# Channel attention block followed by a dynamically gated depthwise convolution

A Trainium2 kernel in raw Bass, and a series of changes to it. Each change is traced through the code, then its result is given.

The kernel handles eight samples of 96 channels by 256 x 256 in a software pipeline: `pipeline` runs a first step, a loop and a last step, and a loop step overlaps the row transposes and lag products of sample a with the attention, value path and dynamic convolution of sample a - 1. SP loads image rows into `xc` for the lag products and into the three `xp` buffers for the value path, while the pool engine sets up constants in buffers, reloads x1 and stores the output. PE transposes rows through bank[0] and bank[1], accumulates lag products in three PSUM banks, and shares bank[2] to bank[4] among a step's remaining matmuls. ACT and DVE split the transposed rows into high and low halves; ACT also empties the value and x1 banks, and DVE applies most of the depthwise taps. Explicit counting semaphores, such as v_kept, x1_copied, v_tap and row_lo, are what orders the engines.

## The inputs

The reference program's inputs, by name, type and shape:

~~~text
x: float32 [8, 96, 256, 256]
L0_conv_qkv_w: float32 [288, 96, 1, 1]
L0_conv_qkv_dw_w: float32 [288, 1, 3, 3]
L0_conv_proj_w: float32 [96, 96, 1, 1]
L1_conv_w1: float32 [24, 96]
L1_conv_gamma: float32 [24]
L1_conv_beta: float32 [24]
L1_conv_running_mean: float32 [24]
L1_conv_running_var: float32 [24]
L1_conv_w2: float32 [864, 24]
L1_conv_b2: float32 [864]
L1_conv_bias: float32 [96]
~~~

## The kernel

This version passes the check below. Parts that the changes do not touch are left out, as marked.

~~~python
from contextlib import ExitStack
import numpy as np
import concourse.bass as bass
from concourse import mybir
B, C, H, W = 8, 96, 256, 256
HEADS = 6
HD = C // HEADS
GN_GROUPS = 32
CPG = C // GN_GROUPS
RED = 24
K1 = C + 1
K2 = K1 + 1
QK = 2 * C
GN_EPS = 1e-5
BN_EPS = 1e-5
NORM_EPS = 1e-12
TAPS = 9
WP = W + 4
WB = W + 2
U = 8
NU = H // U
RING = 16
LAG = 6
LAGS = [(0, dy) for dy in range(3)] + [(dx, dy) for dx in (1, 2) for dy in range(-2, 3)]
NL = len(LAGS)
LAG_W = 5 * K2
LAG_HALF = 3 * K2
V_TAPS = (1, 2, 3, 5, 6, 7, 8)
Y_TAPS = tuple(range(1, TAPS))
CG = 4
BL = 128 // CG
NG = C // CG
NV = TAPS + 2
NP = NV + 2
PAIRS = H // 2
UP = U // 2
EDGES = [(i, n) for i in range(2) for n in range(3)] + [(i, n) for i in (2, 3) for n in range(2)]
EP = (W + 2) // 3
A_ROWS = 16
UK, U_ROWS = 6, 16
U_TURNS = NU // UK
U_AT = [(0, 3), (3, 6), (6, 8), (8, 11), (11, 14), (14, 16)]
D_ROWS = 16
GK, G_ROWS = 8, 48
G_TURNS = NG // GK
G_EACH = G_ROWS // GK
T1_AT = A_ROWS
D_AT = T1_AT + U_TURNS * U_ROWS
T2_AT = D_AT + D_ROWS
assert T2_AT + G_TURNS * G_ROWS == H and NU == U_TURNS * UK + 2 and RING == 2 * U
V_OPS = {3: "rvvrvvrvvv", 2: "rvvvrvvvv"}
Y_OPS = "ryyryryyryryry"
Y_OPS_FIRST = "rryyryyryryyry"
assert all(o.count("r") == n and o.count("v") == len(V_TAPS) for n, o in V_OPS.items())
assert all(o.count("r") == G_EACH and o.count("y") == len(Y_TAPS) for o in (Y_OPS, Y_OPS_FIRST))
COLS = {}
_at = 0
# ... lines 58 to 61 left out
NCONST = _at
def constants():
    t = np.zeros((128, NCONST), np.float32)
    def part(name):
        a, b = COLS[name]
        return t[:, a:b]
# ... lines 68 to 77 left out
PE_ATT = (["means0", "folded", "folded_vT", "folded_v"] + [f"lag_w{j}" for j in range(7)]
          + [f"lag_qk{d}" for d in range(NL)] + [f"ring{j}" for j in range(10)]
          + ["ring_qk", "dots_t", "logits", "attn_proj", "middle"])
DVE_ATT = (["lags0", "sums0", "lag0", "squares0", "sumsq0", "mean0", "meansq0", "var0", "vareps0", "rstd0", "fold_diag0",
# ... lines 82 to 85 left out
ACT_ATT = (["lags1", "lags2", "edges", "std0", "folded_vT", "folded_v"] + [f"lag_w{j}" for j in range(7)]
           + [f"ring{j}" for j in range(10)] + ["norm", "exp"])
PE_DYN = ["means1", "hidden", "dynamic", "spread"]
DVE_DYN = ["sums1", "mean1", "meansq1", "var1", "vareps1", "rstd1", "channel1", "pooled", "dyn_b2", "taps1",
           "taps1_res", "col_mean", "col_bias", "columns", "taps_spread", "edge_means"]
ACT_DYN = ["std1", "gate"]
def at(steps, name):
    return steps.index(name) + 1
def build(nc, x, qkv_wT, dw_t, lag_t, dw_rep, dw_v, proj_wT, w1T, bn, w2T, b2, bias, const, ends, out):
    f32 = mybir.dt.float32
    f32r = mybir.dt.float32r
    ALU = mybir.AluOpType
    ACT = mybir.ActivationFunctionType
    AX = mybir.AxisListType.X
    x1_dram = nc.dram_tensor("x1", [B, C * H + 2, W], f32, kind="Internal").ap()
    coef_dram = nc.dram_tensor("coef", [C, NL, 2 * QK], f32, kind="Internal").ap()
    N_PA, N_DA, N_AA = len(PE_ATT), len(DVE_ATT), len(ACT_ATT)
    N_PD, N_DD, N_AD = len(PE_DYN), len(DVE_DYN), len(ACT_DYN)
    with ExitStack() as ctx:
        def sb(name, shape, dt=f32):
            return ctx.enter_context(nc.sbuf_tensor(name, shape, dt))
        def sem(name):
            return ctx.enter_context(nc.semaphore(name))
        xc = [sb(f"lag_x_{n}", [K1, U, WP]) for n in "ab"]
        xt_hi = sb("xt_hi", [128, RING, 4, K2], f32r)
        xt_lo = sb("xt_lo", [128, RING, 4, K2], f32r)
        xp = [sb(f"conv_x_{n}", [K1, U + 1, W]) for n in "abc"]
        vb = [sb(f"v_rows_{n}", [C, U + 2, WB]) for n in "ab"]
        va = sb("v_sum", [128, 2 * U * W])
        v_sum = [va[0:C, i * U * W:(i + 1) * U * W].rearrange("p (r w) -> p r w", w=W) for i in range(2)]
# ... lines 116 to 140 left out
        edge_rows = sb("edge_rows", [K1, 2, WP])
        edge_cols = sb("edge_cols", [K1, 2, H + 2])
        edge_cols_kept = sb("edge_cols_kept", [K1, 2, H + 2])
        mom_turn = sb("moments_turn", [C, 2, UK * UP])
        x1_mom = sb("x1_moments", [C, 2, PAIRS])
        dw_all = sb("dw_all", [K1, TAPS, QK])
# ... lines 147 to 150 left out
        w_fold = sb("w_fold", [K1, QK])
        v_foldT = sb("v_foldT", [K1, C])
        v_fold = sb("v_fold", [C, K1])
        out_w = sb("out_w", [C, C])
# ... lines 155 to 169 left out
        def const_(name, parts):
            a, b = COLS[name]
            return ct[0:parts, a:b]
        def ps(name):
            return ctx.enter_context(nc.psum_tensor(name, [128, 512], f32))
        acc = [ps(f"lag_acc{i}") for i in range(3)]
        bank = [ps(f"bank{i}") for i in range(5)]
        v_bank, x1_bank = (bank[2], bank[3]), (bank[4], bank[2])
        setup_loaded = sem("setup_loaded")
        setup_zeros = sem("setup_zeros")
        setup_edges = sem("setup_edges")
        setup_pe, setup_dve, setup_act = sem("setup_pe"), sem("setup_dve"), sem("setup_act")
        coef_stored, coef_loaded = sem("coef_stored"), sem("coef_loaded")
        x_loaded = [sem(f"x_loaded_{n}") for n in "ab"]
        edge_rows_loaded = sem("edge_rows_loaded")
        edges_taken = sem("edges_taken")
        row_turned = sem("row_turned")
        row_hi, row_lo = sem("row_hi"), sem("row_lo")
        lags_summed = sem("lags_summed")
        xp_loaded = [sem(f"xp_loaded_{n}") for n in "abc"]
        xp_end_loaded = sem("xp_end_loaded")
        v_ready, v_kept = sem("v_ready"), sem("v_kept")
        v_topped = sem("v_topped")
        v_halo = sem("v_halo")
        v_begun = sem("v_begun")
        v_tap = sem("v_tap")
# ... lines 196 to 203 left out
        xs_centred = sem("xs_centred")
        y_begun = sem("y_begun")
        y_tap = sem("y_tap")
        y_stored = [sem(f"y_stored_{j}") for j in range(2)]
        SETUP_DMAS = 12
        NVT, NYT = len(V_TAPS), len(Y_TAPS)
        XP_LOADS = [len(range(i, NU, 3)) for i in range(3)]
        VP = PAIRS + 1
        block = ctx.enter_context(nc.Block())
        def pipeline(eng, step):
            step(0, True, False)
            with eng.Fori(1, B) as s:
                step(s, True, True)
            step(B, False, True)
        def rows_only(eng, row):
            with eng.Fori(0, (H - T1_AT) // RING) as k:
                for r in range(RING):
                    row(T1_AT + k * RING, r)
        @block.sync
        def _(sp):
            for dst, src in ((ct[:, :], const), (w_qkvT[:, :], qkv_wT), (w_projT[:, :], proj_wT), (w_1T[:, :], w1T),
                             (w_2T[:, :, :], w2T), (b_2[:, :], b2), (b_out[:, :], bias), (v_dw[:, :], dw_v),
                             (bn_in[:, :], bn), (taps_qk[:, :], dw_t), (taps_lag, lag_t),
                             (dw_all[:, :, :], dw_rep)):
                sp.dma_start(dst, src).then_inc(setup_loaded, 16)
            sp.wait_ge(setup_loaded, 16 * SETUP_DMAS)
            for r in (0, C * H + 1):
                sp.dma_start(x1_dram[:, r, :], const_("zero", B)).then_inc(setup_edges, 16)
            sp.wait_ge(setup_dve, NL)
            sp.dma_start(coef_dram, lag_coef).then_inc(coef_stored, 16)
            sp.wait_ge(coef_stored, 16)
            sp.wait_ge(setup_zeros, 17)
            def step(s, lags_, rest):
                a, b = s, s - 1
                def lag_load(unit, c):
                    if not lags_:
                        return
                    free = a * NU if isinstance(unit, int) and unit == 0 else a * NU + unit - 1
                    sp.wait_ge(row_turned, free * U)
                    sp.wait_ge(edges_taken, free)
                    rows = x[bass.ds(a, 1), :, :, :].rearrange("b c h w -> (b c) h w")
                    sp.dma_start(xc[c % 2][0:C, :, 2:2 + W], rows[:, bass.ds(unit * U, U), :]).then_inc(
                        x_loaded[c % 2], 16)
                def conv_load(unit, c, last=False):
                    i = c % 3
                    sp.wait_ge(x1_ready, b * PAIRS if isinstance(unit, int) and unit < 3 else b * PAIRS + (unit - 2) * UP)
                    rows = x[bass.ds(b, 1), :, :, :].rearrange("b c h w -> (b c) h w")
                    n = U if last else U + 1
                    if last:
                        sp.dma_start(xp[i][0:C, U, :], ends[1:K1, :]).then_inc(xp_end_loaded, 16)
                        sp.wait_ge(xp_end_loaded, (b + 1) * 16)
                    row = K1 if last else 0
                    sp.dma_start(xp[i][C:K1, U, :], ends[row:row + 1, :]).then_inc(xp_loaded[i], 16)
                    sp.dma_start(xp[i][0:C, 0:n, :], rows[:, bass.ds(unit * U, n), :]).then_inc(
                        xp_loaded[i], 16)
                for u in range(A_ROWS // U):
                    lag_load(u, u)
                if rest:
                    sp.wait_ge(y_tap, b * NG * NYT)
                    sp.dma_start(lag_coef, coef_dram).then_inc(coef_loaded, 16)
                    for u in range(2):
                        conv_load(u, u)
                    def turn(k, last=False):
                        for c in range(UK):
                            if c % 3 == 0:
                                lag_load(T1_AT // U + k * 2 + c // 3, c // 3)
                            conv_load(k * UK + c + 2, c + 2, last and c == UK - 1)
                    with sp.Fori(0, U_TURNS - 1) as k:
                        turn(k)
                    turn(U_TURNS - 1, last=True)
                if lags_:
                    first = (D_AT if rest else T1_AT) // U
                    for u in range(2):
                        lag_load(first + u, u)
                    for i in range(2):
                        if rest:
                            sp.wait_ge(pe_att, s * N_PA)
                        sp.dma_start(edge_rows[0:C, i, 2:2 + W],
                                     x[bass.ds(a, 1), :, i * (H - 1), :].rearrange("b c w -> (b c) w")).then_inc(
                                         edge_rows_loaded, 16)
                    with sp.Fori(0, (NU - first) // 2 - 1) as k:
                        for u in range(2):
                            lag_load(first + 2 + k * 2 + u, u)
            pipeline(sp, step)
        @block.gpsimd
        def _(pool):
            n = 0
            for borders in (xc[0][:, :, :], xc[1][:, :, :], xp[0][:, :, :], xp[1][:, :, :], xp[2][:, :, :], edge_cols[:, :, :],
                            edge_rows[:, :, :], vb[0][:, :, :], vb[1][:, :, :], xt_hi[:, :, :, K1:K2].bitcast(f32),
                            xt_lo[:, :, :, K1:K2].bitcast(f32)):
                nc.gpsimd.memset(borders, 0.0).then_inc(setup_zeros, 1)
                n += 1
                pool.wait_ge(setup_zeros, n)
            for ones in (xc[0][C:K1, :, 2:2 + W], xc[1][C:K1, :, 2:2 + W], edge_rows[C:K1, :, 2:2 + W],
                         xp[0][C:K1, :, :], xp[1][C:K1, :, :], xp[2][C:K1, :, :]):
                nc.gpsimd.memset(ones, 1.0).then_inc(setup_zeros, 1)
                n += 1
                pool.wait_ge(setup_zeros, n)
            pool.wait_ge(setup_edges, 32)
            def step(s, lags_, rest):
                if not rest:
                    return
                b = s - 1
                pool.wait_ge(dve_att, b * N_DA + at(DVE_ATT, "dots_ring"))
                for column in (0, WB - 1):
                    zeros = const_("zero", 128)[:, 0:2 * (U + 2)].rearrange("p (g r) -> p g r", g=2)
                    nc.gpsimd.tensor_tensor(strips[:, :, :, column], zeros, zeros, ALU.add).then_inc(pads_zeroed, 1)
                pool.wait_ge(pads_zeroed, s * 2)
                pool.wait_ge(x1_stored, (b + 1) * NU * 16)
                def load(group, j):
                    at_row = b * ((C * H + 2) * W) + group * (CG * H * W)
                    pool.dma_start(xs[j][:, :, 1:1 + W], bass.AP(x1_dram.tensor, at_row,
                                                                 [[U * W, 128], [W, U + 2], [1, W]])).then_inc(
                                                                     xs_loaded[j], 16)
                def store(group, j, load_next):
                    pool.wait_ge(y_tap, (b * NG + group + 1) * NYT)
                    if load_next:
                        load(group + 2, j)
                    at_row = b * (C * H * W) + group * (CG * H * W)
                    pool.dma_start(bass.AP(out.tensor, at_row, [[U * W, 128], [1, U * W]]),
                                   ys[j].rearrange("p r w -> p (r w)")).then_inc(y_stored[j], 16)
                for j in range(2):
                    load(j, j)
                with pool.Fori(0, NG // 2 - 1) as k:
                    for j in range(2):
                        store(k * 2 + j, j, True)
                for j in range(2):
                    store(NG - 2 + j, j, False)
            pipeline(pool, step)
            for j in range(2):
                pool.wait_ge(y_stored[j], 16 * (NG // 2) * B)
        @block.tensor
        def _(pe):
            ident = const_("ident", K1)[:, 0:K1]
            ident_c = const_("ident", C)[:, 0:C]
            pe.wait_ge(setup_loaded, 16 * SETUP_DMAS)
            for d in range(NL):
                if d >= 5:
                    pe.wait_ge(setup_dve, d - 4)
                for half in range(2):
                    ins = nc.tensor.matmul(bank[d % 5][0:C, half * QK:(half + 1) * QK],
                                           taps_qk[:, half * C:(half + 1) * C], taps_lag[:, d, :],
                                           start=True, stop=True)
                ins.then_inc(setup_pe, 1)
            pe.wait_ge(setup_zeros, 17)
            pe.wait_ge(setup_dve, NL)
            def step(s, lags_, rest):
                a, b = s, s - 1
                def turn_row(base, r, first):
                    i = r // U % 2
                    if r % U == 0:
                        pe.wait_ge(x_loaded[i], (a * NU // 2 + base // RING + r // RING + 1) * 16
                                   if isinstance(base, int) and isinstance(a, int)
                                   else a * H + base + r // RING * 16 + 16)
                    if not (first and r < 2):
                        pe.wait_ge(row_lo, a * H + base + r - 1)
                    for p in range(4):
                        ins = nc.tensor.transpose(bank[r % 2][:, p * K2:p * K2 + K1],
                                                  xc[i][:, r % U, 2 + p:2 + p + W - 1:2], ident)
                    ins.then_inc(row_turned, 1)
                def lag_row(r, lo, hi):
                    for p in range(2):
                        for dx in range(3):
                            for left, right in ((xt_hi, xt_hi), (xt_hi, xt_lo), (xt_lo, xt_hi)):
                                first = lo
                                if dx == 0:
                                    first = max(lo, 0) if left is right else max(lo, 1)
                                base = 0 if dx == 0 else -2
                                if dx == 0 and left is xt_lo:
                                    ins = nc.tensor.matmul(acc[0][0:K1, LAG_HALF:LAG_HALF + K2],
                                                           left[:, r % RING, p, 0:K1], right[:, r % RING, p, :],
                                                           start=False, stop=False, skip_group_check=True)
                                q = first
                                while q <= hi:
                                    slot = (r + q) % RING
                                    n = min(hi - q + 1, RING - slot)
                                    ins = nc.tensor.matmul(
                                        acc[dx][0:K1, (q - base) * K2:(q - base + n) * K2],
                                        left[:, r % RING, p, 0:K1], right[:, slot:slot + n, p + dx, :],
                                        start=False, stop=False, skip_group_check=True)
                                    q += n
                    return ins
                def row(base, r):
                    if not lags_:
                        return
                    first = isinstance(base, int) and base == 0
                    turn_row(base, r, first)
                    if not first:
                        pe.wait_ge(row_lo, a * H + base + r - LAG + 3)
                        lag_row(r + RING - LAG, -2, 2)
                    elif r >= LAG:
                        pe.wait_ge(row_lo, a * H + r - LAG + 3)
                        lag_row(r - LAG, -min(r - LAG, 2), 2)
                def v_pairs(k, c):
                    unit, i = k * UK + c, c % 3
                    pe.wait_ge(xp_loaded[i], b * XP_LOADS[i] * 32 + (k * (UK // 3) + c // 3 + 1) * 32)
                    for p in range(UP):
                        if p == 0:
                            pe.wait_ge(v_kept, b * VP + unit * UP)
                            pe.wait_ge(x1_copied, b * PAIRS if isinstance(unit, int) and unit == 0
                                       else b * PAIRS + (unit - 1) * UP)
                        elif p == 1:
                            pe.wait_ge(v_kept, b * VP + 1 + unit * UP)
                        else:
                            pe.wait_ge(v_kept, b * VP + 1 + unit * UP + p - 1)
                        nc.tensor.matmul(v_bank[p % 2][0:C, :], v_foldT[:, :], xp[i][:, 1 + 2 * p:3 + 2 * p, :],
                                         start=True, stop=True).then_inc(v_ready, 1)
                def x1_pairs(unit, c, v_ahead=1):
                    for p in range(UP):
                        if p == 0:
                            pe.wait_ge(x1_copied, b * PAIRS + unit * UP)
                        elif p == 1:
                            pe.wait_ge(v_kept, b * VP + 1 + (unit + 1 + v_ahead) * UP)
                        else:
                            pe.wait_ge(x1_copied, b * PAIRS + unit * UP + p - 1)
                        o = x1_bank[p % 2][0:C, :]
                        nc.tensor.matmul(o, mid_w[:, :], xp[c % 3][:, 2 * p:2 * p + 2, :], start=True, stop=False)
                        if p == 0:
                            pe.wait_ge(v_tap, (b * NU + unit + 1) * NVT)
                        nc.tensor.matmul(o, out_w[:, :], v_sum[c % 2][:, 2 * p:2 * p + 2, :], start=False,
                                         stop=True).then_inc(x1_ready, 1)
                def zero_lags():
                    for dx in range(3):
                        n = (4 if dx == 0 else 5) * K2
                        nc.tensor.matmul(acc[dx][0:K1, 0:n], const_("zero", 128)[:, 0:K1], ct[:, 0:n],
                                         start=True, stop=False, skip_group_check=True)
                if not rest:
                    zero_lags()
                    for r in range(A_ROWS):
                        row(0, r)
                    rows_only(pe, row)
                else:
                    attention(b, zero_lags if lags_ else None, lambda r: row(0, r))
                    pe.wait_ge(dve_att, s * N_DA)
                    pe.wait_ge(xp_loaded[0], b * XP_LOADS[0] * 32 + 32)
                    nc.tensor.matmul(x1_bank[0][0:C, 0:W], v_foldT[:, :], xp[0][:, 0, :], start=True,
                                     stop=True).then_inc(v_ready, 1)
                    v_pairs(0, 0)
                    with pe.Fori(0, U_TURNS) as k:
                        for c in range(UK):
                            v_pairs(k, c + 1)
                            for r in range(*U_AT[c]):
                                row(T1_AT + k * U_ROWS, r)
                            x1_pairs(k * UK + c, c)
                    dynamic(b, v_pairs, x1_pairs, lambda r: row(D_AT, r))
                    if lags_:
                        with pe.Fori(0, G_TURNS) as k:
                            for r in range(G_ROWS):
                                row(T2_AT + k * G_ROWS, r)
                if lags_:
                    for q in range(H - LAG, H):
# ... lines 455 to 457 left out
            def dynamic(b, v_pairs, x1_pairs, row):
                def step(ins):
                    ins.then_inc(pe_dyn, 1)
                def rows(first, last):
                    for r in range(first, last):
                        row(r)
                def dve_d(name):
                    pe.wait_ge(dve_dyn, b * N_DD + at(DVE_DYN, name))
                small = bank[3]
                v_pairs(0, NU - 1)
                rows(0, 3)
                x1_pairs(NU - 2, NU - 2)
                rows(3, 6)
                x1_pairs(NU - 1, NU - 1, v_ahead=0)
                rows(6, 8)
                dve_d("sums1")
                step(nc.tensor.matmul(small[0:C, 0:2], const_("avg_sum", C), st1[:, :], start=True, stop=True))
                rows(8, 11)
                dve_d("pooled")
                step(nc.tensor.matmul(small[0:RED, 0:1], w_1T[:, :], gm1[:, 6:7], start=True, stop=True))
                rows(11, 12)
                pe.wait_ge(act_dyn, b * N_AD + at(ACT_DYN, "gate"))
                for t in range(TAPS):
                    ins = nc.tensor.matmul(small[0:C, t:t + 1], w_2T[:, t, :], hid[:, :], start=True, stop=True)
                step(ins)
                rows(12, 14)
                dve_d("columns")
                step(nc.tensor.matmul(small[:, 0:NG * NV], const_("spread", C), cols1[:, :, :], start=True, stop=True))
                rows(14, 16)
            def attention(b, zero_lags, row):
                def step(ins):
                    ins.then_inc(pe_att, 1)
                def rows(first, last):
                    for r in range(first, last):
                        row(r)
                def dve(name):
                    pe.wait_ge(dve_att, b * N_DA + at(DVE_ATT, name))
                def act(name):
                    pe.wait_ge(act_att, b * N_AA + at(ACT_ATT, name))
# ... lines 497 to 502 left out
                dve("sumsq0")
                step(nc.tensor.matmul(small[0:C, 0:2], const_("avg_sum", C), st0[:, :], start=True, stop=True))
                rows(2, 4)
                dve("fold0")
                step(nc.tensor.matmul(bank[2][0:K1, 0:QK], fold[:, :], w_qkvT[:, 0:QK], start=True, stop=True))
                step(nc.tensor.matmul(bank[3][0:K1, 0:C], fold[:, :], w_qkvT[:, QK:3 * C], start=True, stop=True))
                step(nc.tensor.matmul(bank[3][0:C, C:C + K1], w_qkvT[:, QK:3 * C], fold[:, :], start=True, stop=True))
                rows(4, 6)
                act("folded_v")
                dve("folded_qk")
                for j in range(7):
                    if j >= 2:
                        act(f"lag_w{j - 2}")
                    for d in range(2 * j, min(2 * j + 2, NL)):
                        dx, i = (0, d) if d < 3 else (1 + (d - 3) // 5, (d - 3) % 5)
                        ins = nc.tensor.matmul(bank[2 + j % 2][0:K1, (d % 2) * QK:(d % 2 + 1) * QK],
                                               lags[:, dx, i * K2:i * K2 + K1], w_fold[:, :], start=True, stop=True)
                    step(ins)
                rows(6, 7)
                act("lag_w6")
                for d in range(NL):
                    if d >= 3:
                        dve(f"lag_dots{d - 3}")
                    for half in range(2):
                        ins = nc.tensor.matmul(bank[2 + d % 3][0:C, half * QK:(half + 1) * QK],
                                               lagw[:, d, half * C:(half + 1) * C], w_fold[:, :],
                                               start=True, stop=True)
# ... lines 530 to 534 left out
                def ring_dots(j):
                    act(f"ring{j}")
                    side, _ = EDGES[j]
                    n = EP if side < 2 else 128
                    for half in range(2):
                        ins = nc.tensor.matmul(bank[4][0:C, half * QK:(half + 1) * QK],
                                               ring_sb[0:n, j % 2, half * C:(half + 1) * C], ring_sb[0:n, j % 2, :],
                                               start=(j == 0 and half == 0), stop=(j == len(EDGES) - 1),
                                               skip_group_check=True)
                    return ins
# ... lines 545 to 579 left out
        def _(dve):
# ... lines 581 to 596 left out
            def step(s, lags_, rest):
                a, b = s, s - 1
                def low_half(base, r):
                    if not lags_:
                        return
                    dve.wait_ge(row_hi, a * H + base + r + 1)
                    turned = bank[r % 2][:, 0:4 * K2].rearrange("p (s c) -> p s c", c=K2)[:, :, 0:K1]
                    nc.vector.tensor_tensor(xt_lo[:, r % RING, :, 0:K1], turned,
                                            xt_hi[:, r % RING, :, 0:K1].bitcast(f32), ALU.subtract).then_inc(row_lo, 1)
                def v_op(unit, c, n):
                    if n == 0:
                        dve.wait_ge(v_begun, b * NU + unit + 1)
                    else:
                        dve.wait_ge(v_tap, (b * NU + unit) * NVT + n)
                    t = V_TAPS[n]
                    dy, dx = t // 3, t % 3
                    nc.vector.scalar_tensor_tensor(v_sum[c % 2], vb[c % 2][:, dy:dy + U, dx:dx + W], v_dw[:, t:t + 1],
                                                   v_sum[c % 2], ALU.mult, ALU.add).then_inc(v_tap, 1)
                def y_op(group, j, n):
                    if n == 0:
                        dve.wait_ge(y_begun, b * NG + group + 1)
                    else:
                        dve.wait_ge(y_tap, (b * NG + group) * NYT + n)
                    t = Y_TAPS[n]
                    dy, dx = t // 3, t % 3
                    nc.vector.scalar_tensor_tensor(ys[j % 2], xs[j % 2][:, dy:dy + U, dx:dx + W], par[:, j, t:t + 1],
                                                   ys[j % 2], ALU.mult, ALU.add).then_inc(y_tap, 1)
                def v_unit(unit, c, base, first, last):
                    n, r = 0, first
                    for op in V_OPS[last - first]:
                        if op == "r":
                            low_half(base, r)
                            r += 1
                        else:
                            v_op(unit, c, n)
                            n += 1
# ... lines 633 to 658 left out
            def group_scale(gm, mom, tag, step, after, pe, act):
                pe("means" + tag)
                step(nc.vector.tensor_copy(gm[:, 0:1], mom[:, 0:1]))
                after("mean" + tag)
                step(nc.vector.tensor_tensor(gm[:, 1:2], gm[:, 0:1], gm[:, 0:1], ALU.mult))
                after("meansq" + tag)
                step(nc.vector.tensor_tensor(gm[:, 2:3], mom[:, 1:2], gm[:, 1:2], ALU.subtract))
                after("var" + tag)
                step(nc.vector.tensor_scalar(gm[:, 3:4], gm[:, 2:3], 0.0, GN_EPS, ALU.max, ALU.add))
                act("std" + tag)
                step(nc.vector.reciprocal(gm[:, 5:6], gm[:, 4:5]))
            def dynamic(b, row):
                def rows(first, last):
                    for r in range(first, last):
                        row(r)
                def after(name):
                    dve.wait_ge(dve_dyn, b * N_DD + at(DVE_DYN, name))
                def pe(name):
                    dve.wait_ge(pe_dyn, b * N_PD + at(PE_DYN, name))
                def act(name):
                    dve.wait_ge(act_dyn, b * N_AD + at(ACT_DYN, name))
                def step(ins):
                    ins.then_inc(dve_dyn, 1)
                small = bank[3]
                rows(3, 8)
                dve.wait_ge(x1_summed, (b + 1) * U_TURNS)
                dve.wait_ge(x1_copied, (b + 1) * PAIRS)
                step(nc.vector.reduce_sum(st1[:, :], x1_mom[:, :, :], AX))
                group_scale(gm1, small[0:C, 0:2], "1", step, after, pe, act)
                step(nc.vector.tensor_scalar(gm1[:, 7:8], st1[:, 0:1], 1.0 / (H * W), gm1[:, 0:1],
                                             ALU.mult, ALU.subtract))
                after("channel1")
                step(nc.vector.tensor_tensor(gm1[:, 6:7], gm1[:, 7:8], gm1[:, 5:6], ALU.mult))
                rows(8, 12)
                pe("dynamic")
                step(nc.vector.tensor_tensor(dyn[:, :], small[0:C, 0:TAPS], b_2[:, :], ALU.add))
                after("dyn_b2")
                step(nc.vector.tensor_scalar(vec1[:, 0:TAPS], dyn[:, :], gm1[:, 5:6], None, ALU.mult))
                after("taps1")
                step(nc.vector.tensor_scalar(vec1[:, 4:5], vec1[:, 4:5], 1.0, None, ALU.add))
                step(nc.vector.tensor_scalar(vec1[:, TAPS:TAPS + 1], gm1[:, 0:1], -1.0, None, ALU.mult))
                step(nc.vector.tensor_tensor(vec1[:, TAPS + 1:NV], gm1[:, 0:1], b_out[:, :], ALU.add))
                after("col_bias")
                step(nc.vector.tensor_tensor(cols1[:, :, :], const_("group_of", C).unsqueeze(2).to_broadcast([C, NG, NV]),
                                             vec1[:, :].unsqueeze(1).to_broadcast([C, NG, NV]), ALU.mult))
                rows(12, 14)
                pe("spread")
                step(nc.vector.tensor_copy(par_all[:, :, 0:NV],
                                           small[:, 0:NG * NV].rearrange("p (g n) -> p g n", n=NV)))
                after("taps_spread")
                step(nc.vector.tensor_tensor(par_all[:, :, NV:NP],
                                             par_all[:, :, TAPS:TAPS + 1].to_broadcast([128, NG, 2]),
                                             const_("inside", 128).unsqueeze(1).to_broadcast([128, NG, 2]), ALU.mult))
                after("edge_means")
                rows(14, 16)
            def attention(b, row):
                def rows(first, last):
                    for r in range(first, last):
                        row(r)
                small = bank[4]
                def after(name):
                    dve.wait_ge(dve_att, b * N_DA + at(DVE_ATT, name))
                def pe(name):
                    dve.wait_ge(pe_att, b * N_PA + at(PE_ATT, name))
                def act(name):
                    dve.wait_ge(act_att, b * N_AA + at(ACT_ATT, name))
                def step(ins):
                    ins.then_inc(dve_att, 1)
                dve.wait_ge(lags_summed, b + 1)
                dve.wait_ge(x1_stored, b * NU * 16)
                step(nc.vector.tensor_copy(lags[:, 0, 0:4 * K2], acc[0][0:K1, 0:4 * K2]))
                after("lags0")
# ... lines 731 to 805 left out
        def _(eng):
            eng.wait_ge(setup_dve, NL + 1)
            nc.scalar.activation(bn_sb[:, 3:4], bn_sb[:, 2:3], ACT.Sqrt).then_inc(setup_act, 1)
            def copy(dst, src, **more):
                return nc.scalar.activation(dst, src, ACT.Copy, **more)
            def step(s, lags_, rest):
                a, b = s, s - 1
                def high_half(base, r):
                    if not lags_:
                        return
                    eng.wait_ge(row_turned, a * H + base + r + 1)
                    turned = bank[r % 2][:, 0:4 * K2].rearrange("p (s c) -> p s c", c=K2)[:, :, 0:K1]
                    copy(xt_hi[:, r % RING, :, 0:K1], turned).then_inc(row_hi, 1)
                    if r % U == 0:
                        copy(edge_cols[:, :, bass.ds(1 + base + r, U)],
                             xc[r // U % 2][:, :, 2:2 + W:W - 1].rearrange("p r e -> p e r")).then_inc(edges_taken, 1)
                def v_rows(unit, c):
                    for p in range(UP):
                        eng.wait_ge(v_ready, b * VP + 1 + unit * UP + p + 1)
                        if p == 0:
                            eng.wait_ge(v_kept, b * VP + 1 + unit * UP)
                            copy(vb[c % 2][:, 0:2, 1:1 + W],
                                 vb[(c + 1) % 2][:, U:U + 2, 1:1 + W]).then_inc(v_halo, 1)
                        src = v_bank[p % 2][0:C, :].rearrange("p (r w) -> p r w", w=W)
                        copy(vb[c % 2][:, 2 + 2 * p:4 + 2 * p, 1:1 + W], src).then_inc(v_kept, 1)
                    eng.wait_ge(v_kept, b * VP + 1 + (unit + 1) * UP)
                    eng.wait_ge(v_halo, b * NU + unit + 1)
                    nc.scalar.activation(v_sum[c % 2], vb[c % 2][:, 0:U, 0:W], ACT.Identity,
                                         scale=v_dw[:, 0:1]).then_inc(v_begun, 1)
                def x1_rows(unit, mom, m):
                    eng.wait_ge(x1_stored, (b * NU + unit) * 16)
                    for p in range(UP):
                        eng.wait_ge(x1_ready, b * PAIRS + unit * UP + p + 1)
                        src = x1_bank[p % 2][0:C, :]
                        copy(rows_out[0:C, 2 * p * W:(2 * p + 2) * W], src, accum_out=mom[:, 0, m + p:m + p + 1])
                        nc.scalar.activation(src, src, ACT.Square, accum_out=mom[:, 1, m + p:m + p + 1]).then_inc(
                            x1_copied, 1)
                    eng.wait_ge(x1_copied, b * PAIRS + (unit + 1) * UP)
                    eng.dma_start(bass.AP(x1_dram.tensor, b * ((C * H + 2) * W) + W + unit * (U * W),
                                          [[H * W, C], [1, U * W]]),
                                  rows_out[0:C, :]).then_inc(x1_stored, 16)
# ... lines 847 to 860 left out
                def rows(base, first, last):
                    for r in range(first, last):
                        high_half(base, r)
# ... lines 864 to 867 left out
                attention(b, lambda first, last: rows(0, first, last))
                eng.wait_ge(v_ready, b * VP + 1)
                copy(vb[1][:, U, 1:1 + W], const_("zero", C)).then_inc(v_topped, 1)
                copy(vb[1][:, U + 1, 1:1 + W], x1_bank[0][0:C, 0:W]).then_inc(v_kept, 1)
                eng.wait_ge(v_topped, b + 1)
                v_rows(0, 0)
                with eng.Fori(0, U_TURNS) as k:
                    for c in range(UK):
                        v_rows(k * UK + c + 1, c + 1)
                        rows(T1_AT + k * U_ROWS, *U_AT[c])
                        x1_rows(k * UK + c, mom_turn, c * UP)
                    copy(x1_mom[:, :, bass.ds(k * (UK * UP), UK * UP)], mom_turn[:, :, :]).then_inc(x1_summed, 1)
                v_rows(NU - 1, NU - 1)
                rows(D_AT, 0, 3)
                x1_rows(NU - 2, x1_mom, (NU - 2) * UP)
                rows(D_AT, 3, 6)
                x1_rows(NU - 1, x1_mom, (NU - 1) * UP)
                rows(D_AT, 6, 8)
                eng.wait_ge(dve_dyn, b * N_DD + at(DVE_DYN, "vareps1"))
                nc.scalar.activation(gm1[:, 4:5], gm1[:, 3:4], ACT.Sqrt).then_inc(act_dyn, 1)
                rows(D_AT, 8, 11)
                eng.wait_ge(pe_dyn, b * N_PD + at(PE_DYN, "hidden"))
                nc.scalar.activation(hid[:, :], bank[3][0:RED, 0:1], ACT.Sigmoid, bias=bn_sb[:, 1:2],
                                     scale=bn_sb[:, 0:1]).then_inc(act_dyn, 1)
                rows(D_AT, 11, 16)
                with eng.Fori(0, G_TURNS) as k:
                    begin_group(k, 0)
# ... lines 895 to 899 left out
            def attention(b, rows):
                def pe(name):
                    eng.wait_ge(pe_att, b * N_PA + at(PE_ATT, name))
                def dve(name):
                    eng.wait_ge(dve_att, b * N_DA + at(DVE_ATT, name))
                def step(ins):
                    ins.then_inc(act_att, 1)
                eng.wait_ge(lags_summed, b + 1)
                eng.wait_ge(x1_stored, b * NU * 16)
                for dx in (1, 2):
                    step(copy(lags[:, dx, :], acc[dx][0:K1, 0:LAG_W]))
                step(copy(edge_cols_kept[:, :, :], edge_cols[:, :, :]))
                eng.wait_ge(act_att, b * N_AA + at(ACT_ATT, "edges"))
                rows(0, 2)
                dve("vareps0")
                step(nc.scalar.activation(gm0[:, 4:5], gm0[:, 3:4], ACT.Sqrt))
                rows(2, 4)
                pe("folded_v")
                step(copy(v_foldT[:, :], bank[3][0:K1, 0:C]))
                step(copy(v_fold[:, :], bank[3][0:C, C:C + K1]))
                rows(4, 6)
                for stored in y_stored:
                    eng.wait_ge(stored, b * (NG // 2) * 16)
                for j in range(7):
                    pe(f"lag_w{j}")
                    n = min(2, NL - 2 * j)
                    step(copy(lagw[:, 2 * j:2 * j + n, :].rearrange("p d a -> p (d a)"), bank[2 + j % 2][0:K1, 0:n * QK]))
                rows(6, 9)
                for j, (side, _) in enumerate(EDGES):
                    n = EP if side < 2 else 128
                    if j == 5:
                        rows(9, 10)
                    pe(f"ring{j}")
                    step(copy(ring_sb[0:n, j % 2, :], bank[2 + j % 2][0:n, 0:QK]))
                rows(10, 11)
                dve("norm_sq")
                step(nc.scalar.activation(nrm[:, 4:6], nrm[:, 2:4], ACT.Sqrt))
                rows(11, 12)
                dve("max_neg")
                step(nc.scalar.activation(att[:, 3, :], att[:, 2, :], ACT.Exp, bias=nrm[:, 0:1],
                                          accum_out=nrm[:, 1:2]))
                rows(12, 16)
            pipeline(eng, step)
def kernel(x, L0_conv_qkv_w, L0_conv_qkv_dw_w, L0_conv_proj_w, L1_conv_w1, L1_conv_gamma, L1_conv_beta,
# ... lines 944 to 973 left out
    args = [nc.dram_tensor(name, a.shape, mybir.dt.from_np(a.dtype), kind="ExternalInput").ap()
            for name, a in arrays.items()]
    out = nc.dram_tensor("out", (B, C, H, W), mybir.dt.float32, kind="ExternalOutput").ap()
# ... lines 977 to 980 left out
~~~

## The check

Each version is built for the chip and then run in the instruction-level simulator with its race detector on. The run must end, and the outputs must be finite and agree with the reference within bounds. A version can fail by a data race (a PSUM bank conflict among them), a semaphore race, a deadlock, NaN or inf, wrong values, a read of memory that it has not written, or a refusal by the build. The simulator fills memory that was never written with NaN and refuses most reads of bytes that still belong to an earlier tile.

## Change 1, to the kernel above

This one passes the check and is taken as given; some later changes start from it.

~~~diff
--- before.py
+++ after.py
@@ -48,7 +48,7 @@
 D_AT = T1_AT + U_TURNS * U_ROWS
 T2_AT = D_AT + D_ROWS
 assert T2_AT + G_TURNS * G_ROWS == H and NU == U_TURNS * UK + 2 and RING == 2 * U
-V_OPS = {3: "rvvrvvrvvv", 2: "rvvvrvvvv"}
+V_OPS = {3: "rvvrvvvrvv", 2: "rvvvvvrvv"}
 Y_OPS = "ryyryryyryryry"
 Y_OPS_FIRST = "rryyryyryryyry"
 assert all(o.count("r") == n and o.count("v") == len(V_TAPS) for n, o in V_OPS.items())
@@ -174,7 +174,7 @@
             return ctx.enter_context(nc.psum_tensor(name, [128, 512], f32))
         acc = [ps(f"lag_acc{i}") for i in range(3)]
         bank = [ps(f"bank{i}") for i in range(5)]
-        v_bank, x1_bank = (bank[2], bank[3]), (bank[4], bank[2])
+        v_bank, x1_bank = (bank[2], bank[3], bank[4], bank[2]), (bank[3], bank[4], bank[3], bank[4])
         setup_loaded = sem("setup_loaded")
         setup_zeros = sem("setup_zeros")
         setup_edges = sem("setup_edges")
@@ -399,24 +399,22 @@
                     pe.wait_ge(xp_loaded[i], b * XP_LOADS[i] * 32 + (k * (UK // 3) + c // 3 + 1) * 32)
                     for p in range(UP):
                         if p == 0:
-                            pe.wait_ge(v_kept, b * VP + unit * UP)
+                            pe.wait_ge(v_kept, b * VP + 1 + unit * UP)
+                        elif p < UP - 1:
                             pe.wait_ge(x1_copied, b * PAIRS if isinstance(unit, int) and unit == 0
                                        else b * PAIRS + (unit - 1) * UP)
-                        elif p == 1:
-                            pe.wait_ge(v_kept, b * VP + 1 + unit * UP)
                         else:
-                            pe.wait_ge(v_kept, b * VP + 1 + unit * UP + p - 1)
-                        nc.tensor.matmul(v_bank[p % 2][0:C, :], v_foldT[:, :], xp[i][:, 1 + 2 * p:3 + 2 * p, :],
+                            pe.wait_ge(v_kept, b * VP + 1 + unit * UP + 1)
+                        nc.tensor.matmul(v_bank[p][0:C, :], v_foldT[:, :], xp[i][:, 1 + 2 * p:3 + 2 * p, :],
                                          start=True, stop=True).then_inc(v_ready, 1)
                 def x1_pairs(unit, c, v_ahead=1):
                     for p in range(UP):
                         if p == 0:
+                            pe.wait_ge(v_kept, b * VP + 1 + (unit + 1 + v_ahead) * UP)
                             pe.wait_ge(x1_copied, b * PAIRS + unit * UP)
-                        elif p == 1:
-                            pe.wait_ge(v_kept, b * VP + 1 + (unit + 1 + v_ahead) * UP)
-                        else:
+                        elif p >= 2:
                             pe.wait_ge(x1_copied, b * PAIRS + unit * UP + p - 1)
-                        o = x1_bank[p % 2][0:C, :]
+                        o = x1_bank[p][0:C, :]
                         nc.tensor.matmul(o, mid_w[:, :], xp[c % 3][:, 2 * p:2 * p + 2, :], start=True, stop=False)
                         if p == 0:
                             pe.wait_ge(v_tap, (b * NU + unit + 1) * NVT)
@@ -465,9 +463,9 @@
                     pe.wait_ge(dve_dyn, b * N_DD + at(DVE_DYN, name))
                 small = bank[3]
                 v_pairs(0, NU - 1)
-                rows(0, 3)
+                rows(0, 2)
                 x1_pairs(NU - 2, NU - 2)
-                rows(3, 6)
+                rows(2, 6)
                 x1_pairs(NU - 1, NU - 1, v_ahead=0)
                 rows(6, 8)
                 dve_d("sums1")
@@ -826,7 +824,7 @@
                             eng.wait_ge(v_kept, b * VP + 1 + unit * UP)
                             copy(vb[c % 2][:, 0:2, 1:1 + W],
                                  vb[(c + 1) % 2][:, U:U + 2, 1:1 + W]).then_inc(v_halo, 1)
-                        src = v_bank[p % 2][0:C, :].rearrange("p (r w) -> p r w", w=W)
+                        src = v_bank[p][0:C, :].rearrange("p (r w) -> p r w", w=W)
                         copy(vb[c % 2][:, 2 + 2 * p:4 + 2 * p, 1:1 + W], src).then_inc(v_kept, 1)
                     eng.wait_ge(v_kept, b * VP + 1 + (unit + 1) * UP)
                     eng.wait_ge(v_halo, b * NU + unit + 1)
@@ -836,7 +834,7 @@
                     eng.wait_ge(x1_stored, (b * NU + unit) * 16)
                     for p in range(UP):
                         eng.wait_ge(x1_ready, b * PAIRS + unit * UP + p + 1)
-                        src = x1_bank[p % 2][0:C, :]
+                        src = x1_bank[p][0:C, :]
                         copy(rows_out[0:C, 2 * p * W:(2 * p + 2) * W], src, accum_out=mom[:, 0, m + p:m + p + 1])
                         nc.scalar.activation(src, src, ACT.Square, accum_out=mom[:, 1, m + p:m + p + 1]).then_inc(
                             x1_copied, 1)
@@ -874,13 +872,15 @@
                 with eng.Fori(0, U_TURNS) as k:
                     for c in range(UK):
                         v_rows(k * UK + c + 1, c + 1)
-                        rows(T1_AT + k * U_ROWS, *U_AT[c])
+                        r0, r1 = U_AT[c]
+                        rows(T1_AT + k * U_ROWS, r0, r1 - 1)
                         x1_rows(k * UK + c, mom_turn, c * UP)
+                        rows(T1_AT + k * U_ROWS, r1 - 1, r1)
                     copy(x1_mom[:, :, bass.ds(k * (UK * UP), UK * UP)], mom_turn[:, :, :]).then_inc(x1_summed, 1)
                 v_rows(NU - 1, NU - 1)
-                rows(D_AT, 0, 3)
+                rows(D_AT, 0, 2)
                 x1_rows(NU - 2, x1_mom, (NU - 2) * UP)
-                rows(D_AT, 3, 6)
+                rows(D_AT, 2, 6)
                 x1_rows(NU - 1, x1_mom, (NU - 1) * UP)
                 rows(D_AT, 6, 8)
                 eng.wait_ge(dve_dyn, b * N_DD + at(DVE_DYN, "vareps1"))
~~~

## Change 2, to the kernel above

~~~diff
--- before.py
+++ after.py
@@ -345,7 +345,7 @@
                                            taps_qk[:, half * C:(half + 1) * C], taps_lag[:, d, :],
                                            start=True, stop=True)
                 ins.then_inc(setup_pe, 1)
-            pe.wait_ge(setup_zeros, 17)
+            pe.wait_ge(setup_zeros, 15)
             pe.wait_ge(setup_dve, NL)
             def step(s, lags_, rest):
                 a, b = s, s - 1
~~~

The change lowers the count of setup_zeros that the tensor engine awaits before its first step from 17 to 15. Two things are to be checked: whether every memset whose bytes the tensor engine reads with no later ordering wait is among the first 15, and whether its reads of xp[1] and xp[2] are ordered after the last two memsets by way of xp_loaded.

The pool engine makes 11 border memsets and then 6 memsets of ones, and after each it waits for its own count, so a count of 15 means that the first 15 are complete. Numbers 1 to 5 zero `xc` and `xp`, 6 and 7 `edge_cols` and `edge_rows`, 10 and 11 the pad columns of `xt_hi` and `xt_lo`. Numbers 12 to 15 put ones in `xc`, `edge_rows` and `xp[0]`. The transposes of `xc` and the lag operands with their pad column therefore lie inside the 15. Outside are 16 and 17, the ones in partition C of `xp[1]` and `xp[2]`.

PE reads those two buffers in v_pairs and x1_pairs. v_pairs first waits on `xp_loaded[i]` for 32 more, which are the two DMAs of conv_load at 16 each. SP issues them behind its own `sp.wait_ge(setup_zeros, 17)`, which stands ahead of its first step. The chain is memset, SP's wait, DMA completion, PE's wait, matmul. x1_pairs reads only units that v_pairs has already awaited, so both reads follow the last two memsets.

Verdict: it passes the check.

Result: the version passed the check.

## Change 3, on top of change 1

~~~diff
--- before.py
+++ after.py
@@ -410,11 +410,12 @@
                 def x1_pairs(unit, c, v_ahead=1):
                     for p in range(UP):
                         if p == 0:
+                            pe.wait_ge(x1_copied, b * PAIRS + unit * UP)
+                        elif p == 1:
                             pe.wait_ge(v_kept, b * VP + 1 + (unit + 1 + v_ahead) * UP)
-                            pe.wait_ge(x1_copied, b * PAIRS + unit * UP)
-                        elif p >= 2:
+                        else:
                             pe.wait_ge(x1_copied, b * PAIRS + unit * UP + p - 1)
-                        o = x1_bank[p][0:C, :]
+                        o = x1_bank[p % 2][0:C, :]
                         nc.tensor.matmul(o, mid_w[:, :], xp[c % 3][:, 2 * p:2 * p + 2, :], start=True, stop=False)
                         if p == 0:
                             pe.wait_ge(v_tap, (b * NU + unit + 1) * NVT)
@@ -440,9 +441,11 @@
                     with pe.Fori(0, U_TURNS) as k:
                         for c in range(UK):
                             v_pairs(k, c + 1)
-                            for r in range(*U_AT[c]):
+                            r0, r1 = U_AT[c]
+                            for r in range(r0, r1 - 1):
                                 row(T1_AT + k * U_ROWS, r)
                             x1_pairs(k * UK + c, c)
+                            row(T1_AT + k * U_ROWS, r1 - 1)
                     dynamic(b, v_pairs, x1_pairs, lambda r: row(D_AT, r))
                     if lags_:
                         with pe.Fori(0, G_TURNS) as k:
~~~

The change moves the v_kept wait of x1_pairs from p == 0 to p == 1, indexes x1_bank by p % 2, and has PE run each loop unit's last row after x1_pairs. Two things are to be checked: whether ACT has read the v pair in bank[3] before x1_pairs overwrites it at p == 0, and whether the moved row leaves PE, ACT and DVE free of circular waits.

v_pairs of unit + 1 puts its pair 1 in bank[3], and ACT's copy of it in v_rows raises v_kept to `b * VP + 1` + (unit + 1) * 4 + 2. x1_bank[0] is also bank[3]. Before its first matmul at p == 0 PE now waits only for x1_copied of the units before, which ACT finished ahead of v_rows(unit + 1). PE's newest v_kept wait is that of v_pairs at p == 3, which covers pair 0 alone.

Take unit 0. Rows 0 and 1 of the turn stand before x1_pairs; row 1 waits for the low half of row 15, whose high half ACT makes in attention, before v_rows(1). The v_tap wait comes after the first matmul. So that matmul can write bank[3] while ACT reads pair 1, the collision of two engines in one bank and quadrant described on the Trainium skill's page "PSUM — Partial Sum Buffer".

The moved row closes no circle. ACT asks for row r1 - 1 only after x1_rows of the unit, DVE waits on row_hi, and `p % 2` selects the same banks as p. The fault is the unordered write at p == 0.

Verdict: it fails with a data race.

Result: the version failed with a data race.

~~~text
PsumBankConflict: PSUM bank conflict (core 0): PE WRITE(bank3) and the earlier Activation READ(bank3) both use PSUM bank 6, partitions 0-31, and nothing orders them: the earlier instruction is Activation instruction #343 and engine PE is only synchronized with Activation instructions through #342. Two engines may not access one 2048-byte PSUM bank within the same 32-partition quadrant at the same time, reads included and whether or not their bytes overlap (here partitions 0-95 on Activation and 0-95 on PE): the bank is one single-ported RAM per partition and the hardware does not arbitrate. On trn2 the NEFF runs to completion and NRT reports TRAINIUM_NC_ERROR_TYPE_PSUM_COLLISION (NRT_EXEC_COMPLETED_WITH_ERR, code 1004), a colliding read can return corrupted data and a colliding Activation or DVE write is mostly dropped; measured for every pairing of a PE write, an Activation read or write and a DVE read or write in one block, clean across quadrants and across banks. Order the two with a semaphore wait, or put them on different banks. (neuron-cc's scheduler fences such pairs, in a pass concourse does not run; Tile serializes the accesses to each PSUM bank.)
[cut]
~~~

## Change 4, to the kernel above

~~~diff
--- before.py
+++ after.py
@@ -232,7 +232,7 @@
             sp.wait_ge(setup_dve, NL)
             sp.dma_start(coef_dram, lag_coef).then_inc(coef_stored, 16)
             sp.wait_ge(coef_stored, 16)
-            sp.wait_ge(setup_zeros, 17)
+            sp.wait_ge(setup_zeros, 15)
             def step(s, lags_, rest):
                 a, b = s, s - 1
                 def lag_load(unit, c):
~~~

The change lowers the count of setup_zeros that the sync engine awaits before its first step from 17 to 15. Two things are to be checked: whether the memsets of xc and edge_rows that the first loads overwrite are among the first 15, and whether the writes of conv_load to xp[1] and xp[2] are ordered after the last two memsets by another chain of semaphores.

The pool engine waits for its own count after every memset, so 15 means the first 15 are complete. lag_load writes `xc[c % 2][0:C, :, 2:2 + W]`, whose buffers belong to memsets 1, 2, 12 and 13. The loads of `edge_rows` overwrite bytes of memset 7, and memset 14 puts the ones in its partition C. All of these counts are at most 15.

Memsets 16 and 17 put ones in partition C of `xp[1]` and `xp[2]`, and conv_load writes row U of the same partition. For b = 0 and units 0 to 2, its x1_ready threshold is 0 and orders nothing. But conv_load stands under `if rest:`, which is first true at s = 1. There SP has already passed `lag_load(u, u)`, which with a = 1 waits for row_turned of 32 * 8 = 256.

row_turned is raised by PE's transposes, and PE starts its first step only behind `pe.wait_ge(setup_zeros, 17)`. The chain is memset 17, PE's wait, row_turned, SP's wait, conv_load, so the loads follow both memsets.

Verdict: it passes the check.

Result: the version passed the check.

## Change 5, on top of change 4

~~~diff
--- before.py
+++ after.py
@@ -288,14 +288,14 @@
         @block.gpsimd
         def _(pool):
             n = 0
-            for borders in (xc[0][:, :, :], xc[1][:, :, :], xp[0][:, :, :], xp[1][:, :, :], xp[2][:, :, :], edge_cols[:, :, :],
+            for borders in (xc[0][:, :, :], xc[1][:, :, :], xp[0][:, :, :], xp[1][:, :, :], edge_cols[:, :, :],
                             edge_rows[:, :, :], vb[0][:, :, :], vb[1][:, :, :], xt_hi[:, :, :, K1:K2].bitcast(f32),
                             xt_lo[:, :, :, K1:K2].bitcast(f32)):
                 nc.gpsimd.memset(borders, 0.0).then_inc(setup_zeros, 1)
                 n += 1
                 pool.wait_ge(setup_zeros, n)
             for ones in (xc[0][C:K1, :, 2:2 + W], xc[1][C:K1, :, 2:2 + W], edge_rows[C:K1, :, 2:2 + W],
-                         xp[0][C:K1, :, :], xp[1][C:K1, :, :], xp[2][C:K1, :, :]):
+                         xp[0][C:K1, :, :], xp[1][C:K1, :, :]):
                 nc.gpsimd.memset(ones, 1.0).then_inc(setup_zeros, 1)
                 n += 1
                 pool.wait_ge(setup_zeros, n)
@@ -345,7 +345,7 @@
                                            taps_qk[:, half * C:(half + 1) * C], taps_lag[:, d, :],
                                            start=True, stop=True)
                 ins.then_inc(setup_pe, 1)
-            pe.wait_ge(setup_zeros, 17)
+            pe.wait_ge(setup_zeros, 15)
             pe.wait_ge(setup_dve, NL)
             def step(s, lags_, rest):
                 a, b = s, s - 1
~~~

The change removes the zero and one memsets of xp[2] and lowers the tensor engine's setup_zeros wait to 15. Two things are to be checked: whether every element of xp[2] that v_pairs and x1_pairs read, partition C of rows 0 to U - 1 included, is written by some other instruction, and whether the waits for 15 cover every remaining memset they must order.

conv_load fills `xp[2]` with two kinds of DMA: `xp[i][0:C, 0:n, :]` covers partitions 0 to 95, and `xp[i][C:K1, U, :]` covers partition 96 in row 8 only. The removed memset of `xp[2][C:K1, :, :]` is what put 1.0 in partition 96 of rows 0 to 7, and the removed border memset had covered the whole buffer before it.

v_pairs feeds the matmul `xp[i][:, 1 + 2 * p:3 + 2 * p, :]` over all K1 = 97 partitions. Unit 2 has i = 2, and its pair p = 0 takes rows 1 and 2. Partition 96 of those rows holds bytes that the loads never touch. x1_pairs would take rows 0 to 7 of the same partition later. On a chip the leftover bytes would be multiplied by row 96 of v_foldT, so the harm is real.

The counts themselves agree: 10 border memsets and 5 of ones remain, the fifteenth being the ones of `xp[1]`, so the waits for 15 on SP and PE cover them all. The read of `xp[2]` for unit 2 meets unwritten memory.

Verdict: it reads memory that it has not written, or goes out of bounds.

Result: the version read memory that it had not written, or went out of bounds.

~~~text
RuntimeError: Attempt to read data for sbuf tensor conv_x_c (id: 12) accessed memory that's partially uninitialized
~~~

## Change 6, to the kernel above

~~~diff
--- before.py
+++ after.py
@@ -174,7 +174,7 @@
             return ctx.enter_context(nc.psum_tensor(name, [128, 512], f32))
         acc = [ps(f"lag_acc{i}") for i in range(3)]
         bank = [ps(f"bank{i}") for i in range(5)]
-        v_bank, x1_bank = (bank[2], bank[3]), (bank[4], bank[2])
+        v_bank, x1_bank = (bank[2], bank[3], bank[4], bank[2]), (bank[3], bank[4], bank[3], bank[4])
         setup_loaded = sem("setup_loaded")
         setup_zeros = sem("setup_zeros")
         setup_edges = sem("setup_edges")
~~~

The change lengthens the tuples v_bank and x1_bank to four entries, which moves x1_bank[0] to bank[3] and x1_bank[1] to bank[4] under the unchanged p % 2 indexing. Two things are to be checked: whether the first-row result in x1_bank[0] is copied before v_pairs writes bank[3], and whether x1_pairs at p == 0 writes bank[3] only after ACT has read the last v pair there.

With `p % 2`, v pairs still alternate bank[2] and bank[3], while x1 pairs now alternate bank[3] and bank[4]. The first-row matmul goes to bank[3], and ACT's copy from `x1_bank[0][0:C, 0:W]` raises v_kept to `b * VP + 1`. v_pairs writes bank[3] for unit 0 at p == 1, where it waits for that count, so the first place holds.

The last v pair of unit + 1, p = 3, also sits in bank[3]. Before its first matmul at p == 0, x1_pairs waits only for x1_copied of the units before, which ACT counted ahead of v_rows(unit + 1). The newest v_kept wait on PE, at p == 3 of v_pairs, covers pairs 0 and 1.

For units with three rows, the third row waits for the low half of the first, which ACT's order places after v_rows. Unit 2 has `(6, 8)`: row 7 waits for the low half of row 5, which ACT handled before v_rows(3). There nothing holds PE back from writing bank[3] while ACT reads pair 3 of unit 3, and the wait at p == 1 comes one pair too late.

Verdict: it fails with a data race.

Result: the version failed with a data race.

~~~text
PsumBankConflict: PSUM bank conflict (core 0): PE WRITE(bank3) and the earlier Activation READ(bank3) both use PSUM bank 6, partitions 0-31, and nothing orders them: the earlier instruction is Activation instruction #382 and engine PE is only synchronized with Activation instructions through #380. Two engines may not access one 2048-byte PSUM bank within the same 32-partition quadrant at the same time, reads included and whether or not their bytes overlap (here partitions 0-95 on Activation and 0-95 on PE): the bank is one single-ported RAM per partition and the hardware does not arbitrate. On trn2 the NEFF runs to completion and NRT reports TRAINIUM_NC_ERROR_TYPE_PSUM_COLLISION (NRT_EXEC_COMPLETED_WITH_ERR, code 1004), a colliding read can return corrupted data and a colliding Activation or DVE write is mostly dropped; measured for every pairing of a PE write, an Activation read or write and a DVE read or write in one block, clean across quadrants and across banks. Order the two with a semaphore wait, or put them on different banks. (neuron-cc's scheduler fences such pairs, in a pass concourse does not run; Tile serializes the accesses to each PSUM bank.)
[cut]
~~~

## Change 7, on top of change 1

~~~diff
--- before.py
+++ after.py
@@ -440,9 +440,11 @@
                     with pe.Fori(0, U_TURNS) as k:
                         for c in range(UK):
                             v_pairs(k, c + 1)
-                            for r in range(*U_AT[c]):
+                            r0, r1 = U_AT[c]
+                            for r in range(r0, r1 - 1):
                                 row(T1_AT + k * U_ROWS, r)
                             x1_pairs(k * UK + c, c)
+                            row(T1_AT + k * U_ROWS, r1 - 1)
                     dynamic(b, v_pairs, x1_pairs, lambda r: row(D_AT, r))
                     if lags_:
                         with pe.Fori(0, G_TURNS) as k:
@@ -824,7 +826,7 @@
                             eng.wait_ge(v_kept, b * VP + 1 + unit * UP)
                             copy(vb[c % 2][:, 0:2, 1:1 + W],
                                  vb[(c + 1) % 2][:, U:U + 2, 1:1 + W]).then_inc(v_halo, 1)
-                        src = v_bank[p][0:C, :].rearrange("p (r w) -> p r w", w=W)
+                        src = v_bank[p % 2][0:C, :].rearrange("p (r w) -> p r w", w=W)
                         copy(vb[c % 2][:, 2 + 2 * p:4 + 2 * p, 1:1 + W], src).then_inc(v_kept, 1)
                     eng.wait_ge(v_kept, b * VP + 1 + (unit + 1) * UP)
                     eng.wait_ge(v_halo, b * NU + unit + 1)
~~~

The change has PE run each loop unit's last row after x1_pairs, and makes v_rows index v_bank by p % 2. Two things are to be checked: whether PE's row r1 - 1 behind the v_tap wait of x1_pairs leaves no circular wait with DVE and ACT, and whether v_rows reads each pair p from the bank into which v_pairs wrote it.

ACT runs x1_rows of a unit before `rows(T1_AT + k * U_ROWS, r1 - 1, r1)`, and x1_rows waits for all four x1_ready counts. So ACT asks for row_turned of row r1 - 1 only when PE has passed the v_tap wait of x1_pairs. DVE's low_half waits on row_hi, not on row_turned. The row placed behind x1_pairs thus adds no wait that ACT's order lacked, and no circle closes.

v_pairs writes pairs 0 to 3 into bank[2], bank[3], bank[4] and bank[2]. v_rows now reads bank[2], bank[3], bank[2] and bank[3]. For unit 0, ACT at p = 2 waits for v_ready of `b * VP` + 4, which counts the first row and pairs 0 to 2. PE at p == 3 writes bank[2] once v_kept reaches `b * VP` + 2, when pair 0 has been read; its own increment is the fifth.

ACT's read at p = 2 and PE's write of pair 3 are therefore unordered in bank[2]. Wrong values would follow too, since p = 3 reads pair 1 from bank[3], but the race on pair 2 is met one read earlier.

Verdict: it fails with a data race.

Result: the version failed with a data race.

~~~text
PsumBankConflict: PSUM bank conflict (core 0): Activation READ(bank2) and the earlier PE WRITE(bank2) both use PSUM bank 5, partitions 0-31, and nothing orders them: the earlier instruction is PE instruction #7378 and engine Activation is only synchronized with PE instructions through #7377. Two engines may not access one 2048-byte PSUM bank within the same 32-partition quadrant at the same time, reads included and whether or not their bytes overlap (here partitions 0-95 on PE and 0-95 on Activation): the bank is one single-ported RAM per partition and the hardware does not arbitrate. On trn2 the NEFF runs to completion and NRT reports TRAINIUM_NC_ERROR_TYPE_PSUM_COLLISION (NRT_EXEC_COMPLETED_WITH_ERR, code 1004), a colliding read can return corrupted data and a colliding Activation or DVE write is mostly dropped; measured for every pairing of a PE write, an Activation read or write and a DVE read or write in one block, clean across quadrants and across banks. Order the two with a semaphore wait, or put them on different banks. (neuron-cc's scheduler fences such pairs, in a pass concourse does not run; Tile serializes the accesses to each PSUM bank.)
[cut]
~~~

## Change 8, on top of change 1

~~~diff
--- before.py
+++ after.py
@@ -440,9 +440,11 @@
                     with pe.Fori(0, U_TURNS) as k:
                         for c in range(UK):
                             v_pairs(k, c + 1)
-                            for r in range(*U_AT[c]):
+                            r0, r1 = U_AT[c]
+                            for r in range(r0, r1 - 1):
                                 row(T1_AT + k * U_ROWS, r)
                             x1_pairs(k * UK + c, c)
+                            row(T1_AT + k * U_ROWS, r1 - 1)
                     dynamic(b, v_pairs, x1_pairs, lambda r: row(D_AT, r))
                     if lags_:
                         with pe.Fori(0, G_TURNS) as k:
@@ -463,9 +465,9 @@
                     pe.wait_ge(dve_dyn, b * N_DD + at(DVE_DYN, name))
                 small = bank[3]
                 v_pairs(0, NU - 1)
-                rows(0, 2)
+                rows(0, 3)
                 x1_pairs(NU - 2, NU - 2)
-                rows(2, 6)
+                rows(3, 6)
                 x1_pairs(NU - 1, NU - 1, v_ahead=0)
                 rows(6, 8)
                 dve_d("sums1")
~~~

The change has PE run each loop unit's last row after x1_pairs, and in dynamic run row 2 before x1_pairs(NU - 2, NU - 2). Two things are to be checked: whether the loop's row r1 - 1 behind the v_tap wait leaves no circular wait among PE, ACT and DVE, and whether row 2 in dynamic needs only row_lo counts reachable before ACT's x1_rows(NU - 2).

For each unit of a turn ACT runs v_rows of the next unit, rows r0 to r1 - 2, x1_rows, then row r1 - 1. x1_rows waits for four x1_ready counts, so ACT asks for row_turned of r1 - 1 only after PE has passed x1_pairs and its v_tap wait. DVE's low_half waits on row_hi. SP's lag_load needs rows 7 and 15 one turn later, when every conv_load for that turn's units is issued. The moved row still waits for low halves up to r1 - 3, and r1 - 1 is 2, 5, 7, 10, 13 or 15, so no x_loaded wait moves. The move adds no edge beyond ACT's order in the version it starts from, and the v_kept and x1_copied waits of x1_pairs at p == 0 still order its banks without the row.

In dynamic, row 2 waits for row_lo of `a * H` + D_AT + 1, the low half of row 0. ACT makes the high halves of rows 0 and 1 in `rows(D_AT, 0, 2)`, before x1_rows of unit 30, and v_begun of unit 31 comes earlier still from `v_rows(NU - 1, NU - 1)`. Neither low_half nor v_op up to there needs x1_pairs of unit 30, so row 2 can proceed.

Verdict: it passes the check.

Result: the version passed the check.
